# A change to a kernel

A Trainium2 kernel in raw Bass. Each change is traced through the code before it is run; then its result is given, and at the end why.

## The inputs

From the reference program:

~~~python
kernel_name = 'mk_seq_postln_d1_jaxref_r4_4725c7'
_drawn_inputs = setup_inputs
def setup_inputs(seed: int=0):
    np.random.seed(seed)
    _w = jnp.asarray
    def _L0_attn_setup():
        import jax, jax.numpy as jnp
        import numpy as np
        B, S, D, H = (4, 512, 256, 16)
        DH = D // H
        EPS = 1e-06
        def _phi(t):
            return jax.nn.elu(t) + 1.0
        key = jax.random.key(seed)
        ks = jax.random.split(key, 5)
        scale = 1.0 / np.sqrt(D)
        return {'x': jax.random.normal(ks[0], (B, S, D), dtype=jnp.float32), 'Wq': jax.random.normal(ks[1], (D, D), dtype=jnp.float32) * scale, 'Wk': jax.random.normal(ks[2], (D, D), dtype=jnp.float32) * scale, 'Wv': jax.random.normal(ks[3], (D, D), dtype=jnp.float32) * scale, 'Wo': jax.random.normal(ks[4], (D, D), dtype=jnp.float32) * scale}
    _L0_attn_in = _L0_attn_setup()
    def _L0_ffn_setup():
        import jax, jax.numpy as jnp
        import numpy as np
        EPS = 1e-05
        key = jax.random.key(seed)
        kx, kw, kb = jax.random.split(key, 3)
        B, S, K, N = (8, 2048, 256, 256)
        x = jax.random.normal(kx, (B, S, K), dtype=jnp.float32)
        W = jax.random.normal(kw, (N, K), dtype=jnp.float32) * 0.02
        weight_scale = jnp.maximum(jnp.max(jnp.abs(W), axis=1, keepdims=True) / 127.0, EPS)
        weight_int8 = jnp.clip(jnp.round(W / weight_scale), -128, 127).astype(jnp.int8)
        bias = jax.random.normal(kb, (N,), dtype=jnp.float32) * 0.01
        return {'x': x, 'weight_int8': weight_int8, 'weight_scale': weight_scale, 'bias': bias}
    _L0_ffn_in = _L0_ffn_setup()
    _d = {'L0_attn_x': _L0_attn_in['x'], 'L0_attn_Wq': _L0_attn_in['Wq'], 'L0_attn_Wk': _L0_attn_in['Wk'], 'L0_attn_Wv': _L0_attn_in['Wv'], 'L0_attn_Wo': _L0_attn_in['Wo'], 'L0_ffn_weight_int8': _L0_ffn_in['weight_int8'], 'L0_ffn_weight_scale': _L0_ffn_in['weight_scale'], 'L0_ffn_bias': _L0_ffn_in['bias']}
    _x0 = _d['L0_attn_x']
    _d['L0_attn_x'] = jax.random.normal(jax.random.fold_in(jax.random.key(seed), 1), (1, 4096, 256), dtype=_x0.dtype)
    del _x0
    return _d
def setup_inputs(seed=0):
    import zlib
    import numpy as np
    out = dict(_drawn_inputs(seed))
    spreads = {}
    factors = {'L0_attn_Wq': 6.543, 'L0_attn_Wk': 3.508, 'L0_ffn_bias': 5.853}
    for name, (base, spread) in spreads.items():
        noise = np.random.default_rng([zlib.crc32(name.encode()), seed]).standard_normal(out[name].shape)
        drawn = base * np.exp(spread * noise) if base else spread * noise
        out[name] = jnp.asarray(drawn.astype(out[name].dtype))
    for name, factor in factors.items():
        out[name] = (out[name] * factor).astype(out[name].dtype)
    return out
~~~

## The kernel

This version passes the check below. Lines that stand in the diff are not repeated here, as marked.

~~~python
import concourse.bass as bass
from concourse import mybir
from contextlib import ExitStack
def linear_attention_int8_ffn_kernel(nc, x, xT, wq, wk, wv, wo, w8T, w_scale, bias, out):
    fp32, fp32r, bf16, int8 = (mybir.dt.float32, mybir.dt.float32r, mybir.dt.bfloat16, mybir.dt.int8)
    ALU = mybir.AluOpType
    ACT = mybir.ActivationFunctionType
    AX = mybir.AxisListType
    P = 128
    S, D = x.shape
    T = S // P
    DK = D // P
    DH = 16
    H = D // DH
    PAIRS = H // 2
    PR = 2 * DH
    PAD = 3 * DH
    BANKS = 4
    LN_EPS, DEN_EPS, SCALE_FLOOR = 1e-5, 1e-6, 1e-5
    MAGIC = 1.5 * 2.0 ** 23
    G = T // 2
    with ExitStack() as ctx:
        def sb(name, shape, dt=fp32):
            return ctx.enter_context(nc.sbuf_tensor(name, shape, dt))
        def pb(name):
            return ctx.enter_context(nc.psum_tensor(name, [P, 512], fp32))
        def sem(name):
            return ctx.enter_context(nc.semaphore(name))
        X = sb("X", [P, T * D])
        xt = [sb(f"xt{i}", [P, DK, P]) for i in range(2)]
        W = sb("W", [P, DK, 4 * D])
        Whi = sb("Whi", [P, DK, 4 * D], fp32r)
        Wlo = sb("Wlo", [P, DK, 4 * D], fp32r)
        W8 = sb("W8", [P, DK, D // 4], mybir.dt.int32)
        Wb = sb("Wb", [P, DK, D], bf16)
        wscale = sb("wscale", [P, D])
        biasr = sb("biasr", [P, D])
        tri = sb("tri", [P, P])
        anti = sb("anti", [P, P])
        ident = sb("ident", [P, P])
        block_mask = sb("block_mask", [P, P])
# ... lines 42 to 61 stand in the diff
        qT = [sb(f"qT{i}", [P, DK, P]) for i in range(2)]
        state = [sb(f"state{i}", [P, DK, P]) for i in range(2)]
        A = [sb(f"A{i}", [P, BANKS, 4, P]) for i in range(2)]
        oThi = sb("oThi", [P, DK, P], fp32r)
        oTlo = sb("oTlo", [P, DK, P], fp32r)
        xa = [sb(f"xa{i}", [P, D]) for i in range(2)]
        stats = sb("stats", [P, 6])
        mean_var = [sb(f"mean_var{i}", [P, 2]) for i in range(2)]
        var1 = sb("var1", [P, T])
        absmax = sb("absmax", [P, T])
        std1 = sb("std1", [P, T])
        rstd1 = sb("rstd1", [P, T])
        rowmax = sb("rowmax", [P, T])
        gmax = sb("gmax", [P, 1])
        gmax_all = sb("gmax_all", [P, 1])
        xs = sb("xs", [P, 1])
        inv_xs = sb("inv_xs", [P, 1])
        wxs = sb("wxs", [P, D])
        xv = [sb(f"xv{i}", [P, 2 * D]) for i in range(2)]
        xm = [sb(f"xm{i}", [P, 2 * D]) for i in range(2)]
        xi = [sb(f"xi{i}", [P, 2 * DK, P], bf16) for i in range(2)]
        xb = [sb(f"xb{i}", [P, 2 * D]) for i in range(2)]
        r1 = [sb(f"r1{i}", [P, 2 * D]) for i in range(2)]
        r2 = [sb(f"r2{i}", [P, 2 * D]) for i in range(2)]
        stats2 = sb("stats2", [P, 2, 6])
# ... lines 87 to 92 stand in the diff
        ZS = pb("ZS")
        TA = pb("TA")
        TB = pb("TB")
        SC = [pb("SC0"), pb("SC1")]
        OY = pb("OY")
        xt_in = [sem("xt_in0"), sem("xt_in1")]
        x_in = [sem("x_in0"), sem("x_in1")]
        w_in = sem("w_in")
        ffn_in = sem("ffn_in")
        ones_set = sem("ones_set")
        consts = sem("consts")
        pads_zero = sem("pads_zero")
        w_hi = sem("w_hi")
        w_lo = sem("w_lo")
        tri_ready = sem("tri_ready")
        x_hi = sem("x_hi")
        x_lo = sem("x_lo")
# ... lines 110 to 116 stand in the diff
        v_ready = sem("v_ready")
        z_done = sem("z_done")
        qz_done = sem("qz_done")
# ... lines 120 to 129 stand in the diff
        qt_ready = sem("qt_ready")
        kv_done = sem("kv_done")
# ... lines 132 to 138 stand in the diff
        y_done = sem("y_done")
        xa_done = sem("xa_done")
        stats_done = sem("stats_done")
        mean_done = sem("mean_done")
        centred = sem("centred")
        absmax_done = sem("absmax_done")
        var_kept = sem("var_kept")
        wb_ready = sem("wb_ready")
        std1_done = sem("std1_done")
        rstd1_done = sem("rstd1_done")
        rowmax_done = sem("rowmax_done")
        gmax_done = sem("gmax_done")
        gall_done = sem("gall_done")
        xs_done = sem("xs_done")
# ... lines 153 to 159 stand in the diff
        ffn_done = sem("ffn_done")
        xb_done = sem("xb_done")
        r1_done = sem("r1_done")
        r2_done = sem("r2_done")
        stats2_done = sem("stats2_done")
        mv2_done = sem("mv2_done")
        std2_done = sem("std2_done")
        rstd2_done = sem("rstd2_done")
        res_done = sem("res_done")
        stored = [sem("stored0"), sem("stored1")]
        def wait(eng, s, v):
            if not isinstance(v, int) or v > 0:
                eng.wait_ge(s, v)
        def live(t, n=T):
            return not isinstance(t, int) or 0 <= t < n
        def walk(eng, step, first, last, total):
            for n in range(first):
                step(n, n % 2)
            with eng.Fori(first, last - 1, 2) as n:
                for b in range(2):
# ... lines 180 to 191 stand in the diff
            v = buf[:, first:first + n, :].rearrange("p a (c e) -> p a c e", e=DH)
            return v[:, :, 0:PAD // DH:2, :]
        block = ctx.enter_context(nc.Block())
        @block.sync
        def _(sp):
            def load(n, b):
                if live(n):
                    wait(sp, x_lo, n - 1)
                    sp.dma_start(xt[b][:, :, :], xT[:, bass.ds(n * P, P)].rearrange("(k p) s -> p k s", p=P)).then_inc(xt_in[b], 16)
                    wait(sp, x_in[b], (n - b) * 8)
                    sp.dma_start(tile_of(X, n), x[bass.ds(n * P, P), :]).then_inc(x_in[b], 16)
            for i, w in enumerate((wq, wk, wv, wo)):
                sp.dma_start(W[:, :, i * D:(i + 1) * D], w.rearrange("(k p) n -> p k n", p=P)).then_inc(w_in, 16)
            load(0, 0)
            load(1, 1)
            sp.dma_start(W8[:, :, :], w8T.rearrange("(k p) n -> p k n", p=P)).then_inc(ffn_in, 16)
            sp.dma_start(wscale[:, :], w_scale).then_inc(ffn_in, 16)
            sp.dma_start(biasr[:, :], bias).then_inc(ffn_in, 16)
            with sp.Fori(2, T - 1, 2) as n:
# ... lines 211 to 221 stand in the diff
        @block.gpsimd
        def _(pool):
            pool.wait_ge(ones_set, 4)
            pool.affine_select(out=tri[:, :], in_=tri[:, :], compare_op=ALU.is_ge, fill=0.0, base=0,
                               pattern=[[1, P]], channel_multiplier=-1).then_inc(consts, 1)
            pool.affine_select(out=anti[:, :], in_=anti[:, :], compare_op=ALU.is_gt, fill=0.0, base=0,
                               pattern=[[-1, P]], channel_multiplier=1).then_inc(consts, 1)
            pool.affine_select(out=ident[:, :], in_=ident[:, :], compare_op=ALU.is_equal, fill=0.0, base=0,
                               pattern=[[1, P]], channel_multiplier=-1).then_inc(consts, 1)
            bm = block_mask[:, :].rearrange("p (a e) -> p a e", e=DH)
            pool.affine_select(out=bm, in_=bm, compare_op=ALU.is_ge, fill=0.0, base=0,
                               pattern=[[-DH, P // DH], [0, DH]], channel_multiplier=1).then_inc(consts, 1)
            pool.wait_ge(consts, 4)
            pool.affine_select(out=bm, in_=bm, compare_op=ALU.is_ge, fill=0.0, base=DH - 1,
                               pattern=[[DH, P // DH], [0, DH]], channel_multiplier=-1).then_inc(consts, 1)
            def step(n, b):
                if live(n):
                    src = xt[b][:, :, :]
                    wait(pool, x_hi, n + 1)
# ... lines 241 to 264 stand in the diff
        def _(act):
            def step(n, b):
# ... lines 267 to 296 stand in the diff
                                   ACT.Copy).then_inc(ot_hi, 1)
                if live(n):
                    wait(act, v_done, n + 1)
                    wait(act, kv_done, n - 1)
                    act.activation(pairs16(vpad[b], 0, PAIRS),
                                   VP[:, 0:D].rearrange("p (a c e) -> p a c e", c=2, e=DH),
                                   ACT.Copy).then_inc(v_ready, 1)
            def split_x(n, b):
                if live(n):
# ... lines 306 to 333 stand in the diff
        def _(dve):
            for buf in (tri, anti, ident, block_mask):
# ... lines 336 to 345 stand in the diff
            dve.tensor_tensor(Wlo[:, :, :], W[:, :, :], Whi[:, :, :].bitcast(fp32), ALU.subtract).then_inc(w_lo, 1)
# ... lines 347 to 369 stand in the diff
                    wait(dve, z_done, 2 * t + 1)
                    dve.tensor_tensor(qz[:, :], ZS[:, 0:D], phi[c][:, 0:D], ALU.mult).then_inc(qz_done, 1)
                    wait(dve, qz_done, t + 1)
                    dve.tensor_reduce(den[:, :], qz[:, :].rearrange("p (h e) -> p h e", e=DH), AX.X,
                                      ALU.add).then_inc(den_done, 1)
# ... lines 375 to 390 stand in the diff
                    wait(dve, x_in[1 - b], (t - 1 + b) * 8 + 16)
# ... lines 392 to 406 stand in the diff
                    mask(n - 2, b, 2)
                if live(n):
# ... lines 409 to 414 stand in the diff
                    wait(dve, xa_done, n - 2)
                    dve.bn_stats(stats[:, :], xa[1 - b][:, :]).then_inc(stats_done, 1)
                    wait(dve, stats_done, n - 2)
                t = n - 1
                if live(t):
                    wait(dve, kv_done, t + 1)
                    wait(dve, qs_done, t)
                    dve.tensor_tensor(state[b][:, :, :], ZS[:, D:2 * D].rearrange("p (k e) -> p k e", e=P),
                                      block_mask[:, :].unsqueeze(1).broadcast_to([P, DK, P]),
                                      ALU.mult).then_inc(state_ready, 1)
                t = n - 3
                if live(t):
                    dve.bn_aggr(mean_var[1 - b][:, :], stats[:, :]).then_inc(mean_done, 1)
                    wait(dve, mean_done, t + 1)
                    dve.tensor_scalar(tile_of(X, t), xa[1 - b][:, :], mean_var[1 - b][:, 0:1], None,
                                      ALU.subtract).then_inc(centred, 1)
                    wait(dve, centred, t + 1)
                    dve.tensor_scalar(var1[:, bass.ds(t, 1)], mean_var[1 - b][:, 1:2], 0.0, None,
                                      ALU.max).then_inc(var_kept, 1)
                    dve.tensor_reduce(absmax[:, bass.ds(t, 1)], tile_of(X, t), AX.X, ALU.max,
                                      apply_absolute_value=True).then_inc(absmax_done, 1)
                t = n - 2
                if live(t):
                    wait(dve, ot_hi, t + 1)
                    dve.tensor_tensor(oTlo[:, :, :].rearrange("p k t -> p (k t)"), OY[:, 0:D],
                                      oThi[:, :, :].rearrange("p k t -> p (k t)").bitcast(fp32),
                                      ALU.subtract).then_inc(ot_lo, 1)
            pass1(dve, step)
            dve.wait_ge(std1_done, 1)
            dve.reciprocal(rstd1[:, :], std1[:, :]).then_inc(rstd1_done, 1)
            dve.wait_ge(rstd1_done, 1)
            dve.wait_ge(absmax_done, T)
            dve.tensor_tensor(rowmax[:, :], absmax[:, :], rstd1[:, :], ALU.mult).then_inc(rowmax_done, 1)
            dve.wait_ge(rowmax_done, 1)
            dve.tensor_reduce(gmax[:, :], rowmax[:, :], AX.X, ALU.max).then_inc(gmax_done, 1)
            dve.wait_ge(gall_done, 1)
            dve.tensor_scalar(xs[:, :], gmax_all[:, :], 1.0 / 127.0, SCALE_FLOOR, ALU.mult, ALU.max).then_inc(xs_done, 1)
            dve.wait_ge(xs_done, 1)
            dve.reciprocal(inv_xs[:, :], xs[:, :]).then_inc(inv_done, 1)
            dve.tensor_scalar(wxs[:, :], wscale[:, :], xs[:, 0:1], None, ALU.mult).then_inc(wxs_done, 1)
            dve.wait_ge(inv_done, 1)
# ... lines 456 to 468 stand in the diff
                    dve.tensor_tensor(r1[c][:, :].rearrange("p (t d) -> p t d", d=D),
# ... lines 470 to 496 stand in the diff
        @block.tensor
        def _(pe):
            def project(b, bank, width, first):
                terms = [(xhi, Whi), (xhi, Wlo), (xlo, Whi)]
                for i, (xs_, w) in enumerate(terms):
                    for k in range(DK):
                        mm = pe.matmul(bank[:, 0:width], xs_[b][:, k, :], w[:, k, first:first + width],
# ... lines 504 to 510 stand in the diff
                        mm = pe.matmul(SC[j % 2][:, k * D:(k + 1) * D], kT[b][r:r + PR, side, k, :],
                                       q[b][r:r + PR, k, :, :].rearrange("p e t -> p (e t)"),
# ... lines 513 to 519 stand in the diff
                            mm = pe.matmul(OY[PR * j:PR * (j + 1), k * P:(k + 1) * P],
                                           vpad[b][:, 4 * k + j, odd * DH:odd * DH + PR],
                                           A[b][:, j, 2 * k + odd, :], start=False, stop=True,
                                           tile_position=(0, PR * j), skip_group_check=True)
                mm.then_inc(av_done, 1)
            def step(n, b):
                c = 1 - b
                t = n - 1
                if live(t):
                    wait(pe, k_lo, t + 1)
                    wait(pe, state_ready, t)
                    for i in range(2):
                        mm = pe.matmul(ZS[:, 0:D], tri_r[:, :], khl[c][:, i, :],
                                       start=(isinstance(t, int) and t == 0 and i == 0), stop=True,
                                       skip_group_check=True)
                    mm.then_inc(z_done, 1)
                t = n - 3
                if live(t):
                    wait(pe, ot_lo, t + 1)
                    for i, (o, w) in enumerate(((oThi, Whi), (oThi, Wlo), (oTlo, Whi))):
                        for k in range(DK):
                            mm = pe.matmul(OY[:, D:2 * D], o[:, k, :], w[:, k, 3 * D:4 * D],
                                           start=(i == 0 and k == 0), stop=(i == 2 and k == DK - 1),
                                           skip_group_check=True)
                    mm.then_inc(y_done, 1)
                if live(n):
                    wait(pe, x_lo, n + 1)
                    wait(pe, phi_done, n)
# ... lines 548 to 563 stand in the diff
                    wait(pe, state_ready, t)
                    wait(pe, xa_done, t)
                    for k in range(DK):
                        mm = pe.matmul(OY[:, k * P:(k + 1) * P], state[b][:, k, :], qT[b][:, k, :],
                                       start=(k == 0), stop=True, skip_group_check=True)
                    mm.then_inc(qs_done, 1)
                    scores(t, b, 2)
                    scores(t, b, 3)
                if live(n):
                    wait(pe, v_ready, n)
                    project(b, VP, D, 2 * D).then_inc(v_done, 1)
                t = n - 1
                if live(t):
                    wait(pe, qz_done, t + 1)
                    for i in range(2):
                        mm = pe.matmul(ZS[:, 0:D], anti_r[:, :], khl[c][:, i, :], start=False, stop=True,
                                       skip_group_check=True)
                    mm.then_inc(z_done, 1)
                    wait(pe, v_ready, t + 1)
                    for k in range(DK):
                        mm = pe.matmul(ZS[:, D + k * P:D + (k + 1) * P], phi[c][:, D + k * P:D + (k + 1) * P],
                                       pairs16(vpad[c], 4 * k, 4), start=False, stop=True, skip_group_check=True)
                    mm.then_inc(kv_done, 1)
# ... lines 587 to 622 stand in the diff
           L0_ffn_weight_int8, L0_ffn_weight_scale, L0_ffn_bias):
    import numpy as np
    import concourse.bacc as bacc
    from concourse import mybir
    from concourse.bass_utils import run_bass_kernel_spmd
    x = np.ascontiguousarray(L0_attn_x)
    batch, s, d = x.shape
    x = x.reshape(batch * s, d)
    arrays = {
        "x": x,
        "xT": np.ascontiguousarray(x.T),
        "wq": np.ascontiguousarray(L0_attn_Wq),
        "wk": np.ascontiguousarray(L0_attn_Wk),
        "wv": np.ascontiguousarray(L0_attn_Wv),
        "wo": np.ascontiguousarray(L0_attn_Wo),
        "w8T": np.ascontiguousarray(np.asarray(L0_ffn_weight_int8).T).view(np.int32),
        "w_scale": np.ascontiguousarray(np.broadcast_to(np.asarray(L0_ffn_weight_scale).reshape(1, d), (128, d))),
        "bias": np.ascontiguousarray(np.broadcast_to(np.asarray(L0_ffn_bias).reshape(1, d), (128, d))),
    }
    nc = bacc.Bacc("TRN2", target_bir_lowering=False, num_devices=1)
    args = [nc.dram_tensor(f"in_{k}", a.shape, mybir.dt.from_np(a.dtype), kind="ExternalInput").ap()
            for k, a in arrays.items()]
    out = nc.dram_tensor("out", (batch * s, d), mybir.dt.float32, kind="ExternalOutput").ap()
    linear_attention_int8_ffn_kernel(nc, *args, out)
    r = run_bass_kernel_spmd(nc, [{f"in_{k}": a for k, a in arrays.items()}], core_ids=[0])
    return r.results[0]["out"].reshape(batch, s, d)
~~~

## The check

Each version is built for the chip and then run in the instruction-level simulator with its race detector on. The run must end, and the outputs must be finite and agree with the reference within bounds. A version can fail by a data race, a semaphore race, a deadlock, NaN or inf, wrong values, a read of memory that it has not written, or a refusal by the build. The simulator fills memory that was never written with NaN and refuses most reads of bytes that still belong to an earlier tile.

## Change 1, to the kernel above

~~~diff
--- before.py
+++ after.py
@@ -42,20 +42,20 @@
         tri_r = sb("tri_r", [P, P], fp32r)
         anti_r = sb("anti_r", [P, P], fp32r)
         eps_col = sb("eps_col", [P, 1])
-        magic_col = sb("magic_col", [P, 1])
+        magic_col = sb("magic_col", [P, 2])
         xhi = [sb(f"xhi{i}", [P, DK, P], fp32r) for i in range(2)]
         xlo = [sb(f"xlo{i}", [P, DK, P], fp32r) for i in range(2)]
+        neg = [sb(f"neg{i}", [P, 2 * D]) for i in range(2)]
         ex = [sb(f"ex{i}", [P, 2 * D]) for i in range(2)]
         phi = [sb(f"phi{i}", [P, 2 * D]) for i in range(2)]
         khl = [sb(f"khl{i}", [P, 2, D], fp32r) for i in range(2)]
         vpad = [sb(f"vpad{i}", [P, PAIRS, PAD]) for i in range(2)]
-        QEO = 2 * (D + DH)
-        qeo = [sb(f"qeo{i}", [P, QEO]) for i in range(2)]
         qn = [sb(f"qn{i}", [P, D]) for i in range(2)]
         qz = sb("qz", [P, D])
         den = sb("den", [P, H])
         den_eps = sb("den_eps", [P, H])
         rden = [sb(f"rden{i}", [P, H]) for i in range(2)]
+        parity = sb("parity", [P, 2])
         kT = [sb(f"kT{i}", [P, 2, DK, P], fp32r) for i in range(2)]
         qThi = [sb(f"qThi{i}", [P, DK, 2, P], fp32r) for i in range(2)]
         qTlo = [sb(f"qTlo{i}", [P, DK, 2, P], fp32r) for i in range(2)]
@@ -87,6 +87,7 @@
         mv2 = [sb(f"mv2{i}", [P, 2, 2]) for i in range(2)]
         std2 = [sb(f"std2{i}", [P, 2]) for i in range(2)]
         rstd2 = [sb(f"rstd2{i}", [P, 2]) for i in range(2)]
+        shift2 = [sb(f"shift2{i}", [P, 2]) for i in range(2)]
         res = [sb(f"res{i}", [P, 2 * D]) for i in range(2)]
         QK = pb("QK")
         VP = pb("VP")
@@ -110,7 +111,7 @@
         qk_done = sem("qk_done")
         v_done = sem("v_done")
         exp_done = sem("exp_done")
-        min_done = sem("min_done")
+        neg_done = sem("neg_done")
         phi_done = sem("phi_done")
         k_hi = sem("k_hi")
         k_lo = sem("k_lo")
@@ -120,10 +121,10 @@
         den_done = sem("den_done")
         den_eps_done = sem("den_eps_done")
         rden_done = sem("rden_done")
-        qeo_ready = sem("qeo_ready")
         qn_ready = sem("qn_ready")
         kt_done = sem("kt_done")
-        kt_ready = sem("kt_ready")
+        kt_hi = sem("kt_hi")
+        kt_lo = sem("kt_lo")
         qt_done = sem("qt_done")
         qt_hi = sem("qt_hi")
         qt_lo = sem("qt_lo")
@@ -132,7 +133,9 @@
         state_ready = sem("state_ready")
         qs_done = sem("qs_done")
         score_done = sem("score_done")
-        mask_done = sem("mask_done")
+        masked_dve = sem("masked_dve")
+        copied_act = sem("copied_act")
+        masked_pool = sem("masked_pool")
         av_done = sem("av_done")
         ot_hi = sem("ot_hi")
         ot_lo = sem("ot_lo")
@@ -153,7 +156,9 @@
         inv_done = sem("inv_done")
         wxs_done = sem("wxs_done")
         x1_done = sem("x1_done")
+        x1_odd_done = sem("x1_odd_done")
         xv_done = sem("xv_done")
+        shift2_done = sem("shift2_done")
         xm_done = sem("xm_done")
         xit_done = sem("xit_done")
         xi_ready = sem("xi_ready")
@@ -180,12 +185,17 @@
                     step(n + b, b)
             for n in range(last, total):
                 step(n, n % 2)
+        ON_ACT = (3,)
+        ON_DVE = tuple(j for j in range(BANKS) if j not in ON_ACT)
+        def taken(t, j):
+            on, s = (ON_ACT, copied_act) if j in ON_ACT else (ON_DVE, masked_dve)
+            return s, len(on) * t + on.index(j) + 1
         STEPS1 = T + 3
-        STEPS2 = G + 2
+        STEPS2 = G + 5
         def pass1(eng, step):
             walk(eng, step, 4, T, STEPS1)
         def pass2(eng, step):
-            walk(eng, step, 2, G, STEPS2)
+            walk(eng, step, 8, G, STEPS2)
         def tile_of(buf, t, n=1):
             return buf[:, bass.ds(t * D, n * D)]
         def pairs16(buf, first, n):
@@ -211,11 +221,11 @@
                 for b in range(2):
                     load(n + b, b)
             def store(g, b):
-                if live(g - 2, G):
-                    g = g - 2
-                    wait(sp, res_done, 2 * g + 2)
-                    sp.dma_start(out[bass.ds(g * 2 * P, 2 * P), :].rearrange("(t p) d -> p t d", p=P),
-                                 res[b][:, :].rearrange("p (t d) -> p t d", d=D)).then_inc(stored[b], 16)
+                h = g - 5
+                if live(h, G):
+                    wait(sp, res_done, 2 * h + 2)
+                    sp.dma_start(out[bass.ds(h * 2 * P, 2 * P), :].rearrange("(t p) d -> p t d", p=P),
+                                 res[1 - b][:, :].rearrange("p (t d) -> p t d", d=D)).then_inc(stored[1 - b], 16)
             pass2(sp, store)
             for b in range(2):
                 sp.wait_ge(stored[b], 16 * (G // 2))
@@ -241,24 +251,24 @@
                     wait(pool, v_done, n - 1)
                     pool.tensor_tensor(xlo[b][:, :, :], src, xhi[b][:, :, :].bitcast(fp32),
                                        ALU.subtract).then_inc(x_lo, 1)
-                t = n - 1
-                if live(t):
-                    c = 1 - b
-                    wait(pool, rden_done, t + 1)
-                    wait(pool, qt_done, t - 1)
-                    pool.tensor_tensor(qn[c][:, :].rearrange("p (h e) -> p h e", e=DH),
-                                       phi[c][:, 0:D].rearrange("p (h e) -> p h e", e=DH),
-                                       rden[c][:, :].unsqueeze(2).broadcast_to([P, H, DH]),
-                                       ALU.mult).then_inc(qn_ready, 1)
+                t = n - 2
+                if live(t):
+                    for i, j in enumerate(ON_ACT):
+                        wait(pool, copied_act, len(ON_ACT) * t + i + 1)
+                        a = A[b][:, j, :, :]
+                        pool.tensor_tensor(a, a, tri[:, :].unsqueeze(1).broadcast_to([P, 4, P]),
+                                           ALU.mult).then_inc(masked_pool, 1)
             pass1(pool, step)
             pool.wait_ge(gmax_done, 1)
             pool.partition_all_reduce(gmax_all[:, :], gmax[:, :], P, bass.bass_isa.ReduceOp.max).then_inc(gall_done, 1)
             def group(g, b):
-                if live(g, G):
-                    wait(pool, x1_done, 2 * g + 2)
-                    wait(pool, r2_done, g - 1)
-                    for i in range(2):
-                        pool.tensor_tensor(xb[b][:, i * D:(i + 1) * D], tile_of(X, 2 * g + i), biasr[:, :],
+                h = g - 1
+                if live(h, G):
+                    wait(pool, x1_done, h + 1)
+                    wait(pool, x1_odd_done, h + 1)
+                    wait(pool, r2_done, h - 1)
+                    for i in range(2):
+                        pool.tensor_tensor(xb[1 - b][:, i * D:(i + 1) * D], tile_of(X, 2 * h + i), biasr[:, :],
                                            ALU.add).then_inc(xb_done, 1)
             pass2(pool, group)
         @block.scalar
@@ -267,30 +277,37 @@
                 t = n - 2
                 if live(t):
                     wait(act, qt_done, t + 1)
+                    wait(act, qs_done, t - 1)
                     wait(act, score_done, BANKS * (t - 1))
-                    act.activation(qThi[b][:, :, :, :].rearrange("p k e t -> p (k e t)"), TB[:, :],
-                                   ACT.Copy).then_inc(qt_hi, 1)
-                    wait(act, qs_done, t - 1)
-                    act.activation(qT[b][:, :, :].rearrange("p k t -> p (k t)"), TA[:, 0:D],
-                                   ACT.Copy).then_inc(qt_ready, 1)
+                    src = TB[:, 0:D].rearrange("p (k t) -> p k t", k=DK)
+                    act.activation(qT[b][:, :, :], src, ACT.Copy).then_inc(qt_ready, 1)
+                    for odd in range(2):
+                        act.activation(qThi[b][:, :, odd, :], src, ACT.Copy,
+                                       scale=parity[:, odd:odd + 1]).then_inc(qt_hi, 1)
                 if live(n):
                     wait(act, qk_done, n + 1)
+                    act.activation(neg[b][:, :], QK[:, :], ACT.Relu, scale=-1.0).then_inc(neg_done, 1)
+                    wait(act, neg_done, n + 1)
                     wait(act, phi_done, n - 1)
-                    act.activation(ex[b][:, :], QK[:, :], ACT.Exp).then_inc(exp_done, 1)
+                    act.activation(ex[b][:, :], neg[b][:, :], ACT.Exp, scale=-1.0).then_inc(exp_done, 1)
                 t = n - 1
                 if live(t):
                     wait(act, kt_done, t + 1)
                     wait(act, score_done, BANKS * (t - 1))
-                    act.activation(kT[1 - b][:, :, :, :].rearrange("p a k s -> p (a k s)"), TA[:, :],
-                                   ACT.Copy).then_inc(kt_ready, 1)
+                    act.activation(kT[1 - b][:, 0, :, :].rearrange("p k s -> p (k s)"), TA[:, 0:D],
+                                   ACT.Copy).then_inc(kt_hi, 1)
                 if live(n):
                     wait(act, phi_done, n + 1)
-                    wait(act, kt_done, n - 1)
                     wait(act, z_done, 2 * (n - 1))
                     act.activation(khl[b][:, 0, :], phi[b][:, D:2 * D], ACT.Copy).then_inc(k_hi, 1)
                 split_x(n + 1, 1 - b)
                 t = n - 2
                 if live(t):
+                    for j in ON_ACT:
+                        wait(act, score_done, BANKS * t + j + 1)
+                        wait(act, av_done, t - 1)
+                        act.activation(A[b][:, j, :, :].rearrange("p h t -> p (h t)"), SC[j % 2][:, :],
+                                       ACT.Copy).then_inc(copied_act, 1)
                     wait(act, av_done, t + 1)
                     wait(act, y_done, t)
                     act.activation(oThi[:, :, :].rearrange("p k t -> p (k t)"), OY[:, 0:D],
@@ -306,28 +323,42 @@
                     wait(act, xt_in[b], (n - b) * 8 + 16)
                     wait(act, v_done, n - 1)
                     act.activation(xhi[b][:, :, :], xt[b][:, :, :], ACT.Copy).then_inc(x_hi, 1)
-            act.wait_ge(pads_zero, 5)
             split_x(0, 0)
+            act.wait_ge(pads_zero, 3)
+            act.wait_ge(tri_ready, 3)
             walk(act, step, 4, T - 2, STEPS1)
             act.wait_ge(var_kept, T)
             act.activation(std1[:, :], var1[:, :], ACT.Sqrt, bias=eps_col[:, 0:1]).then_inc(std1_done, 1)
             def group(g, b):
-                if live(g, G):
-                    for i in range(2):
-                        t = 2 * g + i
-                        act.activation(tile_of(X, t), tile_of(X, t), ACT.Copy,
-                                       scale=rstd1[:, bass.ds(t, 1)]).then_inc(x1_done, 1)
-                h = g - 1
+                h = g - 2
                 if live(h, G):
                     wait(act, xit_done, h + 1)
                     wait(act, ffn_done, h - 1)
-                    act.activation(xi[1 - b][:, :, :].rearrange("p k t -> p (k t)"),
-                                   [TA, TB][1 - b][:, :], ACT.Identity,
-                                   bias=magic_col[:, 0:1]).then_inc(xi_ready, 1)
-                h = g - 2
+                    act.activation(xi[b][:, :, :].rearrange("p k t -> p (k t)"), [TA, TB][b][:, :], ACT.Identity,
+                                   bias=magic_col[:, 1:2]).then_inc(xi_ready, 1)
+                if live(g, G):
+                    t = 2 * g
+                    act.activation(tile_of(X, t), tile_of(X, t), ACT.Copy,
+                                   scale=rstd1[:, bass.ds(t, 1)]).then_inc(x1_done, 1)
+                h = g - 1
+                if live(h, G):
+                    wait(act, x1_odd_done, h + 1)
+                    wait(act, xm_done, h - 1)
+                    for i in range(2):
+                        act.activation(xv[1 - b][:, i * D:(i + 1) * D], tile_of(X, 2 * h + i), ACT.Identity,
+                                       bias=magic_col[:, 0:1], scale=inv_xs[:, 0:1]).then_inc(xv_done, 1)
+                h = g - 4
                 if live(h, G):
                     wait(act, mv2_done, 2 * h + 2)
                     act.activation(std2[b][:, :], mv2[b][:, :, 1], ACT.Sqrt, bias=eps_col[:, 0:1]).then_inc(std2_done, 1)
+                h = g - 5
+                if live(h, G):
+                    c = 1 - b
+                    wait(act, shift2_done, h + 1)
+                    wait(act, stored[c], (h - c) * 8)
+                    for i in range(2):
+                        act.activation(res[c][:, i * D:(i + 1) * D], r2[c][:, i * D:(i + 1) * D], ACT.Identity,
+                                       bias=shift2[c][:, i:i + 1], scale=rstd2[c][:, i:i + 1]).then_inc(res_done, 1)
             act.wait_ge(rstd1_done, 1)
             pass2(act, group)
         @block.vector
@@ -336,10 +367,9 @@
                 dve.memset(buf[:, :], 1.0).then_inc(ones_set, 1)
             for buf in vpad + [state[0]]:
                 dve.memset(buf[:, :, :], 0.0).then_inc(pads_zero, 1)
-            for buf in qeo:
-                dve.memset(buf[:, :], 0.0).then_inc(pads_zero, 1)
             dve.memset(eps_col[:, :], LN_EPS).then_inc(ones_set, 1)
-            dve.memset(magic_col[:, :], -MAGIC).then_inc(ones_set, 1)
+            for i, v in enumerate((MAGIC, -MAGIC)):
+                dve.memset(magic_col[:, i:i + 1], v).then_inc(ones_set, 1)
             dve.wait_ge(w_in, 64)
             dve.tensor_copy(Whi[:, :, :], W[:, :, :]).then_inc(w_hi, 1)
             dve.wait_ge(w_hi, 1)
@@ -347,23 +377,30 @@
             dve.wait_ge(consts, 5)
             dve.tensor_copy(tri_r[:, :], tri[:, :]).then_inc(tri_ready, 1)
             dve.tensor_copy(anti_r[:, :], anti[:, :]).then_inc(tri_ready, 1)
+            dve.tensor_reduce(parity[:, :], block_mask[:, :].rearrange("p (a c e) -> p c a e", c=2, e=DH)[:, :, :, 0],
+                              AX.X, ALU.add).then_inc(tri_ready, 1)
             dve.wait_ge(ffn_in, 48)
             dve.tensor_copy(Wb[:, :, :], W8[:, :, :].bitcast(int8)).then_inc(wb_ready, 1)
-            dve.wait_ge(pads_zero, 5)
-            dve.wait_ge(ones_set, 6)
+            dve.wait_ge(pads_zero, 3)
+            dve.wait_ge(ones_set, 7)
+            dve.wait_ge(tri_ready, 3)
             def mask(t, b, k):
+                if k in ON_ACT:
+                    return
                 wait(dve, score_done, BANKS * t + k + 1)
                 wait(dve, av_done, t - 1)
                 dve.tensor_tensor(A[b][:, k, :, :], SC[k % 2][:, :].rearrange("p (h t) -> p h t", t=P),
                                   tri[:, :].unsqueeze(1).broadcast_to([P, 4, P]),
-                                  ALU.mult).then_inc(mask_done, 1)
+                                  ALU.mult).then_inc(masked_dve, 1)
             def step(n, b):
                 t = n - 2
                 if live(t):
-                    wait(dve, qt_hi, t + 1)
-                    dve.tensor_tensor(qTlo[b][:, :, :, :].rearrange("p k e t -> p (k e t)"), TB[:, :],
-                                      qThi[b][:, :, :, :].rearrange("p k e t -> p (k e t)").bitcast(fp32),
-                                      ALU.subtract).then_inc(qt_lo, 1)
+                    for odd in range(2):
+                        wait(dve, qt_hi, 2 * t + odd + 1)
+                        dve.scalar_tensor_tensor(out=qTlo[b][:, :, odd, :], in0=qT[b][:, :, :],
+                                                 scalar=parity[:, odd:odd + 1],
+                                                 in1=qThi[b][:, :, odd, :].bitcast(fp32),
+                                                 op0=ALU.mult, op1=ALU.subtract).then_inc(qt_lo, 1)
                 t = n - 1
                 if live(t):
                     c = 1 - b
@@ -375,16 +412,13 @@
                     wait(dve, den_done, t + 1)
                     dve.tensor_scalar(den_eps[:, :], den[:, :], DEN_EPS, None, ALU.add).then_inc(den_eps_done, 1)
                     wait(dve, den_eps_done, t + 1)
-                    wait(dve, qn_ready, t - 1)
                     dve.reciprocal(rden[c][:, :], den_eps[:, :]).then_inc(rden_done, 1)
                     wait(dve, rden_done, t + 1)
                     wait(dve, qt_done, t - 1)
-                    dve.tensor_tensor(
-                        qeo[c][:, :].rearrange("p (c r) -> p c r", c=2)[:, :, 0:D].rearrange(
-                            "p c (a e) -> p a c e", e=PR)[:, :, :, 0:DH],
-                        phi[c][:, 0:D].rearrange("p (a c e) -> p a c e", c=2, e=DH),
-                        rden[c][:, :].rearrange("p (a c) -> p a c", c=2).unsqueeze(3).broadcast_to([P, PAIRS, 2, DH]),
-                        ALU.mult).then_inc(qeo_ready, 1)
+                    dve.tensor_tensor(qn[c][:, :].rearrange("p (h e) -> p h e", e=DH),
+                                      phi[c][:, 0:D].rearrange("p (h e) -> p h e", e=DH),
+                                      rden[c][:, :].unsqueeze(2).broadcast_to([P, H, DH]),
+                                      ALU.mult).then_inc(qn_ready, 1)
                 t = n - 3
                 if live(t):
                     wait(dve, y_done, t + 1)
@@ -392,15 +426,11 @@
                     dve.tensor_tensor(xa[1 - b][:, :], OY[:, D:2 * D], tile_of(X, t), ALU.add).then_inc(xa_done, 1)
                 if live(n - 2):
                     mask(n - 2, b, 0)
-                if live(n):
-                    wait(dve, exp_done, n + 1)
-                    dve.tensor_scalar(ex[b][:, :], ex[b][:, :], 1.0, None, ALU.min).then_inc(min_done, 1)
                 if live(n - 2):
                     mask(n - 2, b, 1)
                 if live(n):
-                    wait(dve, min_done, n + 1)
+                    wait(dve, exp_done, n + 1)
                     wait(dve, kv_done, n - 1)
-                    wait(dve, qn_ready, n - 1)
                     dve.scalar_tensor_tensor(out=phi[b][:, :], in0=QK[:, :], scalar=1.0, in1=ex[b][:, :],
                                              op0=ALU.add, op1=ALU.max).then_inc(phi_done, 1)
                 if live(n - 2):
@@ -409,6 +439,11 @@
                     wait(dve, k_hi, n + 1)
                     dve.tensor_tensor(khl[b][:, 1, :], phi[b][:, D:2 * D], khl[b][:, 0, :].bitcast(fp32),
                                       ALU.subtract).then_inc(k_lo, 1)
+                if live(n - 1):
+                    wait(dve, kt_hi, n)
+                    dve.tensor_tensor(kT[1 - b][:, 1, :, :].rearrange("p k s -> p (k s)"), TA[:, 0:D],
+                                      kT[1 - b][:, 0, :, :].rearrange("p k s -> p (k s)").bitcast(fp32),
+                                      ALU.subtract).then_inc(kt_lo, 1)
                 if live(n - 2):
                     mask(n - 2, b, 3)
                 if live(n - 3):
@@ -456,13 +491,10 @@
             dve.wait_ge(wxs_done, 1)
             def group(g, b):
                 if live(g, G):
-                    wait(dve, x1_done, 2 * g + 2)
-                    dve.tensor_scalar(xv[b][:, :], tile_of(X, 2 * g, 2), inv_xs[:, 0:1], 127.0,
-                                      ALU.mult, ALU.min).then_inc(xv_done, 1)
-                    wait(dve, xv_done, g + 1)
-                    wait(dve, xit_done, g - 1)
-                    dve.tensor_scalar(xm[b][:, :], xv[b][:, :], -128.0, MAGIC, ALU.max, ALU.add).then_inc(xm_done, 1)
-                h = g - 1
+                    t = 2 * g + 1
+                    dve.tensor_scalar(tile_of(X, t), tile_of(X, t), rstd1[:, bass.ds(t, 1)], None,
+                                      ALU.mult).then_inc(x1_odd_done, 1)
+                h = g - 3
                 c = 1 - b
                 if live(h, G):
                     wait(dve, ffn_done, h + 1)
@@ -470,27 +502,35 @@
                                       SC[c][:, :].rearrange("p (t d) -> p t d", d=D),
                                       wxs[:, :].unsqueeze(1).broadcast_to([P, 2, D]),
                                       ALU.mult).then_inc(r1_done, 1)
+                h = g - 1
+                if live(h, G):
+                    wait(dve, xv_done, 2 * h + 2)
+                    wait(dve, xit_done, h - 1)
+                    dve.tensor_scalar(xm[c][:, :], xv[c][:, :], MAGIC + 127.0, MAGIC - 128.0,
+                                      ALU.min, ALU.max).then_inc(xm_done, 1)
+                h = g - 3
+                if live(h, G):
                     wait(dve, r1_done, h + 1)
                     wait(dve, xb_done, 2 * h + 2)
+                    wait(dve, res_done, 2 * (h - 1))
                     dve.tensor_tensor(r2[c][:, :], r1[c][:, :], xb[c][:, :], ALU.add).then_inc(r2_done, 1)
+                h = g - 4
+                if live(h, G):
+                    wait(dve, std2_done, h + 1)
+                    dve.reciprocal(rstd2[b][:, :], std2[b][:, :]).then_inc(rstd2_done, 1)
+                h = g - 3
+                if live(h, G):
                     wait(dve, r2_done, h + 1)
                     for i in range(2):
                         dve.bn_stats(stats2[:, i, :], r2[c][:, i * D:(i + 1) * D]).then_inc(stats2_done, 1)
                     wait(dve, stats2_done, 2 * h + 2)
-                h = g - 2
-                if live(h, G):
-                    wait(dve, std2_done, h + 1)
-                    dve.reciprocal(rstd2[b][:, :], std2[b][:, :]).then_inc(rstd2_done, 1)
+                h = g - 4
+                if live(h, G):
                     wait(dve, rstd2_done, h + 1)
-                    if not isinstance(h, int):
-                        dve.wait_ge(stored[b], (h - b) * 8)
-                    elif h >= 2:
-                        dve.wait_ge(stored[b], 16 * (h // 2))
-                    for i in range(2):
-                        dve.tensor_scalar(res[b][:, i * D:(i + 1) * D], r2[b][:, i * D:(i + 1) * D],
-                                          mv2[b][:, i, 0:1], rstd2[b][:, i:i + 1],
-                                          ALU.subtract, ALU.mult).then_inc(res_done, 1)
-                if live(g - 1, G):
+                    dve.scalar_tensor_tensor(out=shift2[b][:, :], in0=mv2[b][:, :, 0], scalar=-1.0, in1=rstd2[b][:, :],
+                                             op0=ALU.mult, op1=ALU.mult).then_inc(shift2_done, 1)
+                h = g - 3
+                if live(h, G):
                     for i in range(2):
                         dve.bn_aggr(mv2[c][:, i, :], stats2[:, i, :]).then_inc(mv2_done, 1)
             pass2(dve, group)
@@ -504,7 +544,8 @@
                                        start=(i == 0 and k == 0), stop=(i == 2 and k == DK - 1))
                 return mm
             def scores(t, b, j):
-                wait(pe, mask_done, BANKS * t + j - 1)
+                before = taken(t, j - 2) if j >= 2 else taken(t - 1, j + 2)
+                wait(pe, *before)
                 r = PR * j
                 for k in range(DK):
                     for i, (side, q) in enumerate(((0, qThi), (0, qTlo), (1, qThi))):
@@ -513,7 +554,8 @@
                                        start=(k == 0 and i == 0), stop=(i == 2), skip_group_check=True)
                 mm.then_inc(score_done, 1)
             def values(t, b):
-                wait(pe, mask_done, BANKS * (t + 1))
+                wait(pe, masked_dve, len(ON_DVE) * (t + 1))
+                wait(pe, masked_pool, len(ON_ACT) * (t + 1))
                 for k in range(DK):
                     for odd in range(2):
                         for j in range(BANKS):
@@ -548,16 +590,14 @@
                     project(b, QK, 2 * D, 0).then_inc(qk_done, 1)
                 t = n - 1
                 if live(t):
-                    wait(pe, qt_ready, t)
-                    for i in range(2):
-                        for k in range(DK):
-                            a = (i * DK + k) * P
-                            mm = pe.transpose(TA[:, a:a + P], khl[c][:, i, k * P:(k + 1) * P].bitcast(fp32), ident[:, :])
+                    wait(pe, kt_lo, t)
+                    for k in range(DK):
+                        mm = pe.transpose(TA[:, k * P:(k + 1) * P], phi[c][:, D + k * P:D + (k + 1) * P], ident[:, :])
                     mm.then_inc(kt_done, 1)
                 t = n - 2
                 if live(t):
-                    wait(pe, qt_lo, t + 1)
-                    wait(pe, kt_ready, t + 1)
+                    wait(pe, qt_lo, 2 * (t + 1))
+                    wait(pe, kt_lo, t + 1)
                     scores(t, b, 0)
                     scores(t, b, 1)
                     wait(pe, qt_ready, t + 1)
@@ -587,36 +627,32 @@
                 if live(n - 2):
                     values(n - 2, b)
                 if live(t):
-                    wait(pe, qeo_ready, t + 1)
-                    wait(pe, kt_ready, t + 1)
+                    wait(pe, qn_ready, t + 1)
+                    wait(pe, qt_hi, 2 * t)
                     for k in range(DK):
-                        for odd in range(2):
-                            a = (2 * k + odd) * P
-                            pe.transpose(TB[:, a:a + P], qeo[c][:, odd * D + k * P:odd * D + (k + 1) * P], ident[:, :])
-                    wait(pe, qn_ready, t + 1)
-                    for k in range(DK):
-                        mm = pe.transpose(TA[:, k * P:(k + 1) * P], qn[c][:, k * P:(k + 1) * P], ident[:, :])
+                        mm = pe.transpose(TB[:, k * P:(k + 1) * P], qn[c][:, k * P:(k + 1) * P], ident[:, :])
                     mm.then_inc(qt_done, 1)
-            pe.wait_ge(pads_zero, 5)
+            pe.wait_ge(pads_zero, 3)
             pe.wait_ge(w_lo, 1)
             pe.wait_ge(tri_ready, 2)
             pass1(pe, step)
             def group(g, b):
-                if live(g, G):
-                    wait(pe, xm_done, g + 1)
-                    wait(pe, xi_ready, g - 1)
-                    for j in range(2 * DK):
-                        mm = pe.transpose([TA, TB][b][:, j * P:(j + 1) * P], xm[b][:, j * P:(j + 1) * P], ident[:, :])
-                    mm.then_inc(xit_done, 1)
-                h = g - 1
+                h = g - 2
                 if live(h, G):
                     wait(pe, xi_ready, h + 1)
                     wait(pe, r1_done, h - 1)
                     for i in range(2):
                         for k in range(DK):
-                            mm = pe.matmul(SC[1 - b][:, i * D:(i + 1) * D], xi[1 - b][:, i * DK + k, :], Wb[:, k, :],
+                            mm = pe.matmul(SC[b][:, i * D:(i + 1) * D], xi[b][:, i * DK + k, :], Wb[:, k, :],
                                            start=(i == 0 and k == 0), stop=(k == DK - 1), skip_group_check=True)
                     mm.then_inc(ffn_done, 1)
+                h = g - 1
+                if live(h, G):
+                    wait(pe, xm_done, h + 1)
+                    wait(pe, xi_ready, h - 1)
+                    for j in range(2 * DK):
+                        mm = pe.transpose([TA, TB][1 - b][:, j * P:(j + 1) * P], xm[1 - b][:, j * P:(j + 1) * P], ident[:, :])
+                    mm.then_inc(xit_done, 1)
             pe.wait_ge(wb_ready, 1)
             pass2(pe, group)
 def kernel(L0_attn_x, L0_attn_Wq, L0_attn_Wk, L0_attn_Wv, L0_attn_Wo,
~~~

### Trace

1. Hunks, in order.
- Buffers: `magic_col` becomes [P,2]; `neg`, `parity`, `shift2` are added; `qeo` goes.
- Semaphores: `min_done`, `qeo_ready`, `kt_ready`, `mask_done` go. `neg_done`, `kt_hi`, `kt_lo`, `masked_dve`, `copied_act`, `masked_pool`, `x1_odd_done`, `shift2_done` come.
- `taken` maps a score bank to its reader; STEPS2 = G+5; pass 2 walks from 8.
- `store` is shifted to h = g-5, on `res[1-b]`.
- Pool: the `qn` product leaves; an in-place mask of `A[b][:, 3]` comes; `xb` moves to h = g-1.
- ACT pass 1: `qT`, `qThi` from TB, `neg`, `kT` hi from TA, a copy of SC[1] to A.
- ACT pass 2: `xi` at g-2, even x1 at g, `xv` at g-1, `std2` at g-4, `res` at g-5.
- DVE: new memsets, `parity`, `qTlo`, `qn`, `phi`, `kT` lo; pass 2 has odd x1, r1, xm, r2, reciprocal, stats, `shift2`, `bn_aggr`.
- PE: score waits, transposes of `phi` and `qn`, pass 2 reordered.

2. Setup counts. `ones_set` gets 4 + 1 + 2 = 7, and DVE waits for 7. `pads_zero` gets 2 + 1 = 3, waited as 3. `tri_ready` reaches 3, and ACT and DVE wait for 3. `parity` reduces a [P,2,4] view of `block_mask` after `consts` 5: entry c is 1 when the 16-row block of p has parity c. That selects the rows where the old `qeo` had nonzero heads.

3. phi. `neg = Relu(-QK)`, then `exp(-neg)`, equals min(exp, 1). `wait(act, neg_done, n + 1)` orders the same-engine read. QK is rewritten only after `phi_done` n, and phi follows exp. For `phi[b]`, the tile n-2 readers are kt and kv on PE, covered by `kv_done` n-1, and `qn` on DVE, covered by the earlier `qt_hi` wait in the same step. `khl[b]` has lost its `kt_done` wait, but no transpose reads `khl` now; z uses are covered by `z_done` 2(n-1).

4. TA. PE waits `kt_lo` t, so both readers of tile t-1 have finished; DVE waits `kt_hi` before it reads the bank, so ACT and DVE do not collide. `kT[:,1]` reuse is covered by the `score_done` wait on ACT before `kt_hi`.

5. TB. The transposes of t wait `qt_hi` 2t, and the three ACT reads of t-1 precede that count. DVE reads `qT`, not TB, after `qt_hi` 2t+odd+1; `qt_ready` is earlier on ACT, whose queue the Trainium skill's PSUM page calls strict FIFO. Reuse of `qT` and `qThi` is held by `qs_done` t-1 and `score_done` 4(t-1). The two SBUF tensors of `scalar_tensor_tensor` both start at partition 0.

6. Scores at t = 5: j=0 waits `masked_dve` 15 (bank 2 of tile 4), j=1 waits `copied_act` 5, j=2 waits `masked_dve` 16, j=3 waits 17. All match the reader of that SC bank. `values` waits `masked_dve` 18 and `masked_pool` 6. Pool touches A in SBUF only, after `copied_act` t+1, so no PSUM operand reaches it.

7. Is there a cycle in pass 1? PE scores 3 of n-2 need mask 1, which comes before phi(n) on DVE. ACT reaches its copy after `khl(n)` and `split_x(n+1)`, needing phi(n) and `v_done` n, which is tile n-1. PE project(n) needs `x_lo` n+1, and Pool reaches that after the mask of n-3. No cycle appears.

8. Pass 2 indices. T = 32, G = 16: static g 0..7, loop 8..15, tail 16..20. At g = 20, h = 15 for `res` and store. In the loop h = g-5 is at least 3. `stored[c]` waits (h-c)*8: h=2 gives 16, h=3 with c=1 gives 16. The final store wait of 128 is eight stores of 16.

9. Pass 2 reuse. r2 waits `res_done` 2(h-1), so `res` of h-2 has read `r2[c]`; the same wait covers `rstd2` and `shift2`. `xv`, `xm`, `xi`, `xb` each wait for the reader two groups back. SC[b] waits `r1_done` h-1. In ring order, DVE r1(g-3) needs PE group g-1, xm(g-1) needs ACT group g, and `res`(g-5) needs `shift2` from DVE group g-1. No cycle.

10. Arithmetic. `x*inv + MAGIC`, clamped to MAGIC+127 and MAGIC-128, then minus MAGIC, is the old rounding and clamp. `r2*rstd - mean*rstd` is the old normalisation.

11. Who orders the `xv` reads of X? `xv` reads tiles 2h and 2h+1. The odd tile is written by DVE and waited by `wait(act, x1_odd_done, h + 1)`. The even tile is written by ACT itself: `act.activation(tile_of(X, t), ...).then_inc(x1_done, 1)`. ACT never waits on `x1_done`. `inv_xs` is safe, since DVE passes `inv_done` before its odd x1.

12. Can another wait imply it? At group g ≥ 2 the `xi` step waits `xit_done` g-1, which needs xm(g-2), which needs both xv(g-2). Those were issued on ACT after x1 of group g-1, so FIFO completion covers tile 2(g-1). The tail at g = 16 is covered too, by `xit_done` 15.

13. At g = 1, `xi` has h = -1 and is not live. ACT issues x1 on tile 2, then waits `x1_odd_done` 1 and skips `xm_done` -1. `x1_odd_done` comes from DVE's odd tile 1, which does not depend on ACT's x1. `rstd1_done` is older than both. So xv(0) reads tile 0, written by x1(0), with only program order and one intervening ACT instruction between.

14. Is program order enough? The Trainium skill's VectorE page measures stale same-engine reads without a semaphore, ScalarE's accumulator output included. It says an intervening DVE op removes the measured effect, but gives no such guarantee for ScalarE, and says the compiler wants a semaphore for a same-engine read-after-write. The printed code waits on such dependencies even across an intervening instruction, as with `stats_done` before `bn_aggr`. The access remains unordered by any completion.

15. Weighing. Pass 1, banks, counts and values close. The remaining fault is ACT's read of X tile 0 at group 1 with no `x1_done` wait, on every schedule. The forecast is a data race there; the doubt is whether ACT's own order suffices for the detector.

Verdict before the run: it fails with a data race (chance of passing: 36 in 100).

### Result

The version failed with a data race.

~~~text
RaceCondition: Single-core race (core 0)
READ(X) without proper synchronization with prior op WRITE(X) which is Activation instruction #354, but this READ is only synchronized with Activation instructions through #353.
Prior Instruction I-571 : ACT Activation wait:S[rstd1_done]>=1 out=[dt.float32@X_set:[[8192, 128], [1, 256]]] in=[dt.float32@X_set:[[8192, 128], [1, 256]], 0, dt.float32@rstd1_set:[[32, 128], [1, 1]], 0] func=ActivationFunctionType.Copy  update:S[x1_done]++1
Current Instruction I-574 : ACT Activation wait:S[x1_odd_done]>=1 out=[dt.float32@xv0_set:[[512, 128], [1, 256]]] in=[dt.float32@X_set:[[8192, 128], [1, 256]], dt.float32@magic_col_set:[[2, 128], [1, 1]], dt.float32@inv_xs_set:[[1, 128], [1, 1]], 0] func=ActivationFunctionType.Identity  update:S[xv_done]++1
~~~

## Trying a fix

Step 13 found it. I-571 is x1 of tile 0, Activation #354; I-574 is the first `xv` read, waiting only `x1_odd_done` 1, with Activation completion known through #353. It needs `x1_done` h + 1 before the read, counting even tile 2h.

~~~diff
--- before.py
+++ after.py
@@ -343,4 +343,5 @@
                 h = g - 1
                 if live(h, G):
+                    wait(act, x1_done, h + 1)
                     wait(act, x1_odd_done, h + 1)
                     wait(act, xm_done, h - 1)
~~~

`x1_done` rises once per group, so h + 1 counts exactly the even tiles through 2h. All of them are issued on ACT before the wait, in the tail too, so no deadlock follows. The next x1 increment may already be queued, but it comes after the counted ones on the same engine. The remaining risk is a fault later in pass 2; the reuse waits for `xv`, `r2`, `shift2` and `res` recount correctly. Chance of passing: 88 in 100.

The patched version passed the check.

The run confirms that the added wait closes the reported race and that no other fault appears in the simulator; the patched version was not run on a chip. The patch cures the fault. From group 2 the `xit_done` wait already covers the counted write, so the new wait adds order only at group 1, behind a write already issued. It gives up no part of the change, and the printed code shows no other place to mend.

## Why change 1 failed

The rule comes from the message: a read on the engine that wrote the data still needs a completion that covers the write.

In the passing kernel `xv` was computed on DVE after `wait(dve, x1_done, 2 * g + 2)`. The change moved it to ACT and dropped that wait.

Harm on a chip is unclear. The Trainium skill's VectorE page measures stale same-engine reads with no semaphore, for ScalarE an accumulator output used as the next op's `scale`. Here a full activation lies between, and the intervening op that the page names as removing the effect is a DVE op.

The trace in hindsight. Steps 11 to 13 decided it, and they hold: ACT never waits on `x1_done`, later groups are covered through `xit_done`, and group 1 is not. Step 3 lists the readers of `phi[b]` of tile n-2 incompletely: ACT's `khl` copy and DVE's `qz` and `k_lo` instructions read it too. The `kv_done` wait covers them, since PE waits for `k_lo` and `qz_done` before the `kv` matmuls. The doubt left in steps 14 and 15, whether ACT's program order satisfies the detector, is settled: it does not. Whether the chip would read stale data there is not run.

To carry over. When a consumer moves onto the engine that produces its input, check that some wait before the read still covers the completion of the write, either on the producer's own semaphore or on one that implies it. Test the first groups separately, where the waits that cover later groups are not yet live.
